# A change to a kernel

A Trainium2 kernel in raw Bass. Each change is traced through the code before it is run; then its result is given, and at the end why.

## The inputs

From the reference program:

~~~python
kernel_name = 'mk_flamingo_gated_d1_seqx_r4_4e5f4d'
~~~

The reference program's inputs, by name, type and shape:

~~~text
x: float32 [8, 256, 512]
ctx_2048: float32 [8, 256, 512]
mask_BxS2_bk0: bool [8, 256]
g_xattn: float32 [1]
g_ffn: float32 [1]
L0_ffn_w_router: float32 [8, 512]
L0_ffn_w_gate: float32 [8, 192, 512]
L0_ffn_w_up: float32 [8, 192, 512]
L0_ffn_w_down: float32 [8, 512, 192]
~~~

## The kernel

This version passes the check below. Parts that the changes do not touch are left out, as marked.

~~~python
import concourse.bass as bass
from concourse import mybir
from concourse.alu_op_type import AluOpType as ALU
from contextlib import ExitStack
B, S, D = 8, 256, 512
T = B * S
E, I = 8, 192
NTK = 16
NT = 39
NTP = 40
KC = 4
DW = 520
ROWS = T + 128
NU = 5 * E
NST = 8
SPLIT = [0, 1, 1] + [2] * 15 + [1] * 4
NUA = NU - 4
HOLD = [3, 5, 7, 9]
NXT = 7
EPS = 1e-5
RB = 6
SCALE = float(D) ** -0.5
def flamingo(nc, x, ctxn, ctxt, mask, gates, wr, wgu, wd1, wd2, cst, cstb, out):
    fp32 = mybir.dt.float32
    f32r = mybir.dt.float32r
    bf16 = mybir.dt.bfloat16
    i32 = mybir.dt.int32
    u32 = mybir.dt.uint32
    ACT = mybir.ActivationFunctionType
    AX = mybir.AxisListType
    x2s = nc.dram_tensor("x2s", [ROWS, DW], fp32, kind="Internal").ap()
    ctx = ExitStack()
    with ctx:
        def sb(name, shape, dt=fp32, where=None):
            return (where or ctx).enter_context(nc.sbuf_tensor(name, shape, dt))
        def pb(name):
            return ctx.enter_context(nc.psum_tensor(name, [128, 512], fp32))
        def sem(name):
            return ctx.enter_context(nc.semaphore(name))
        WGh = sb("WGh", [128, E, KC, 2 * I], f32r)
        WGl = sb("WGl", [128, E, KC, 2 * I], f32r)
        WD1h = sb("WD1h", [128, E, D], f32r)
        WD1l = sb("WD1l", [128, E, D], f32r)
        WD2 = sb("WD2", [128, E, D], f32r)
        WGhf = WGh[:].rearrange("p e k c -> p (e k c)")
        WGlf = WGl[:].rearrange("p e k c -> p (e k c)")
        CS = sb("CS", [128, 446])
        ident = CS[:, 0:128]
        io128 = CS[:, 128:256]
        tv = CS[:, 256:272]
        io8 = CS[:, 272:304].rearrange("p (i k e) -> p i k e", i=2, k=2)
        lte = CS[:, 320:336].rearrange("p (a e) -> p a e", a=2)
        lq = CS[:, 336:337]
        eq = CS[:, 337:338]
        rcol = CS[:, 338:339]
        eps2 = CS[:, 340:341]
        mhalf = CS[:, 341:342]
        io40 = CS[:, 342:382]
        ones64 = CS[:, 382:446]
        CB = sb("CB", [128, 272], bf16)
        tri = CB[:, 0:128]
        onesb = CB[:, 128:256]
        idb = CB[0:B, 256:264]
        ebr = CB[0:1, 264:272]
        WR = sb("WR", [128, KC, E])
        rs1 = sb("rs1", [128, 16])
        rs2 = sb("rs2", [128, 16])
        nb1 = sb("nb1", [128, 16])
        nb2 = sb("nb2", [128, 16])
        mv1 = sb("mv1", [128, 16, 2])
        mv2 = sb("mv2", [128, 16, 2])
        st = sb("st", [128, 2, 6])
        nmx = sb("nmx", [128, 16])
        rsum = sb("rsum", [128, 16])
        rinv = sb("rinv", [128, 16])
        GB = sb("GB", [128, 10])
        comb = sb("comb", [128, 16, E])
        Rn = sb("Rn", [128, 9, E], bf16)
        Rt = sb("Rt", [128, E], bf16)
        MS = sb("MS", [128, 8, 2, E], bf16)
        IXI = sb("IXI", [128, NTP], i32)
        ER = sb("ER", [1, NTP], i32)
        a = ExitStack()
        X = sb("X", [128, NXT, D], where=a)
        CT = sb("CT", [128, 2, KC, S], where=a)
        CX = sb("CX", [128, 2, 2, D], where=a)
        XL = sb("XL", [128, D], where=a)
        XLT = sb("XLT", [128, 2, KC, 128], where=a)
        P = sb("P", [128, 2, S], where=a)
        PT = sb("PT", [128, 2, 2, 128], where=a)
        Y2 = sb("Y2", [128, 2, D], where=a)
        Y2T = sb("Y2T", [128, KC, 128], where=a)
        WS = sb("WS", [128, 2, 512], where=a)
        TA = sb("TA", [128, 4, 128], f32r, where=a)
        TB = sb("TB", [128, 4, 128], f32r, where=a)
        Z = Y2[:].rearrange("p i d -> p (i d)")[:, 0:DW]
        mrow = sb("mrow", [B, S], mybir.dt.uint8, where=a)
        mbf = P[0:B, 0, :]
# ... lines 99 to 109 left out
        OH = sb("OH", [128, 2, 2, E], where=a)
        pc = sb("pc", [128, 2, 2, E], where=a)
        pr = sb("pr", [128, 2, 2, E], where=a)
        sl = sb("sl", [128, 2, 2], where=a)
        Qi = sb("Qi", [128, 2, 2], i32, where=a)
        rr = sb("rr", [128, 2, 2], where=a)
        nti = sb("nti", [128, E], i32, where=a)
        ntf = sb("ntf", [128, E], where=a)
        pn = sb("pn", [128, 2, E], where=a)
        sv = sb("sv", [128, 2], where=a)
        bad = sb("bad", [128, 1], where=a)
        jq = sb("jq", [128, 1], where=a)
        sel = sb("sel", [128, NTP], where=a)
        selE = sb("selE", [128, NTP, E], bf16, where=a)
        eq8 = lte[:, 1, :]
        Tsb = sb("Tsb", [128, 128], where=a)
        zz = P[:, 0, 0:NTP]
        a.close()
        b_ = ExitStack()
        NX = 6
        XG = sb("XG", [128, NX, DW], where=b_)
        XTh = sb("XTh", [128, 2, KC, 128], f32r, where=b_)
        XTl = sb("XTl", [128, 2, KC, 128], f32r, where=b_)
        SG = sb("SG", [128, 2, I], where=b_)
        H = sb("H", [128, 2, 256], where=b_)
        HTh = sb("HTh", [128, 2, 2, 128], f32r, where=b_)
        HTl = sb("HTl", [128, 2, 2, 128], f32r, where=b_)
        YT = sb("YT", [128, 3, D], where=b_)
        EJ = sb("EJ", [128, NTP, E], where=b_)
        cj8 = sb("cj8", [128, 2, E], where=b_)
        cj = sb("cj", [128, 4], where=b_)
        b_.close()
        A0, A1, S0, S1, PO, PL, PC, PTB = [pb(n) for n in ("A0", "A1", "S0", "S1", "PO", "PL", "PC", "PTB")]
        SC = [S0, S1]
        def LG(b):
            return PL if b < B - 1 else A0
        s_c = sem("s_c")
        s_m = sem("s_m")
        s_cb2 = sem("s_cb2")
        s_x = [sem(f"s_xb{i}") for i in range(NXT)]
        s_ct = [sem(f"s_ct{i}") for i in range(2)]
        s_cx = [sem(f"s_cx{i}") for i in range(2)]
        s_ws = [sem(f"s_ws{i}") for i in range(NST)]
        s_z = sem("s_z")
        s_zd = sem("s_zd")
        s_d = sem("s_d")
        s_gt = sem("s_gt")
# ... lines 157 to 188 left out
        s_cb = sem("s_cb")
        s_oh = sem("s_oh")
        s_tab = sem("s_tab")
        s_wh = sem("s_wh")
        s_wl = sem("s_wl")
        s_so = [sem(f"s_so{i}") for i in range(4)]
        s_sy = [sem(f"s_sy{i}") for i in range(2)]
        s_scb = sem("s_scb")
        s_cnt = sem("s_cnt")
        s_tsb = sem("s_tsb")
        s_sel = sem("s_sel")
        s_ixp = sem("s_ixp")
        s_ixi = sem("s_ixi")
        s_erp = sem("s_erp")
        s_er = sem("s_er")
        s_ejp = sem("s_ejp")
        s_ej = sem("s_ej")
        s_g = [sem(f"s_g{i}") for i in range(NX)]
        s_tx = sem("s_tx")
        s_xh = sem("s_xh")
        s_xlo = sem("s_xlo")
        s_gu = sem("s_gu")
        s_sg = sem("s_sg")
        s_h = sem("s_h")
        s_th = sem("s_th")
        s_hh = sem("s_hh")
        s_hl = sem("s_hl")
        s_dn = sem("s_dn")
        s_cj = sem("s_cj")
        s_y = sem("s_y")
        s_add = sem("s_add")
        block = ctx.enter_context(nc.Block())
        def part(u):
            return u // 5, (u % 5 if u < NU - 5 else (u - 1) % 5)
        def wunit(u):
            e, n = part(u)
            if n < 3:
                c = slice(1536 * e + 512 * n, 1536 * e + 512 * n + 512)
                return wgu[3 * e + n], WGlf[:, c].bitcast(fp32), WGhf[:, c], WGlf[:, c]
            if n == 4:
                return wd2[e], WS[:, e % 2, :], WD2[:, e, :], WD2[64:128, e, :]
            return wd1[e], WD1l[:, e, :].bitcast(fp32), WD1h[:, e, :], WD1l[:, e, :]
        def units(s):
            return range(*[min(NUA, sum(SPLIT[:max(0, n)])) for n in (s, s + 1)])
        STEPS = NTK + 9
        @block.sync
        def _(sp):
            def loadx(k):
                if k >= NXT:
                    sp.wait_ge(s_so[(k - NXT) % 4], 16 * ((k - NXT) // 4 + 1))
                    sp.wait_ge(s_y2, k - NXT + 1)
                sp.dma_start(X[:, k % NXT, :], x[k // 2][:, k % 2, :]).then_inc(s_x[k % NXT], 16)
            def loadct(b):
                if b >= 2:
                    sp.wait_ge(s_sc, 2 * (b - 1))
                sp.dma_start(CT[:, b % 2, :, :], ctxt[b]).then_inc(s_ct[b % 2], 16)
            def loadcx(b):
                if b >= 2:
                    sp.wait_ge(s_pv, 2 * (b - 1))
                sp.dma_start(CX[:, b % 2, :, :], ctxn[b]).then_inc(s_cx[b % 2], 16)
            def rows(to, k):
                return to[k // 2 * S:(k // 2 + 1) * S, :].rearrange("(p i) d -> p i d", i=2)[:, k % 2, :]
            def loadw(u):
                if part(u)[1] == 4 and u >= 10:
                    sp.wait_ge(s_wl, 5 * part(u)[0] - 5)
                sp.dma_start(wunit(u)[1], wunit(u)[0]).then_inc(s_ws[u % NST], 16)
            loadx(0)
            sp.dma_start(CS[:, :], cst).then_inc(s_c, 16)
            sp.dma_start(mrow[:], mask).then_inc(s_m, 16)
            sp.dma_start(gr[:, :], gates).then_inc(s_m, 16)
            sp.dma_start(CB[:, :], cstb).then_inc(s_cb2, 16)
            loadx(1)
            loadct(0)
            loadcx(0)
            loadx(2)
            sp.dma_start(WR[:, :, :], wr).then_inc(s_cb2, 16)
            loadx(3)
            loadct(1)
            loadcx(1)
            for u in units(1):
                loadw(u)
            for k in range(4, NXT):
                loadx(k)
            sp.wait_ge(s_z, 1)
            sp.dma_start(x2s[T:ROWS, :], Z).then_inc(s_zd, 16)
            sp.dma_start(out[T:ROWS, :], Z[:, 0:D]).then_inc(s_zd, 16)
            for s in range(STEPS + 2):
                if s % 2 == 1 and 2 <= (s + 1) // 2 < B:
                    loadct((s + 1) // 2)
                if s % 2 == 0 and 2 <= s // 2 < B:
                    loadcx(s // 2)
                if NXT <= s + 3 < NTK:
                    loadx(s + 3)
                for u in units(s + 2):
                    loadw(u)
                if s == NTK + 3:
                    for u in range(NUA, NU):
                        loadw(u)
                k = s - 4
                if 0 <= k < NTK:
                    sp.wait_ge(s_y2, k + 1)
                    sp.dma_start(rows(x2s, k)[:, 0:D], Y2[:, k % 2, :]).then_inc(s_sy[k % 2], 16)
                k = s - 3
                if 0 <= k < NTK:
                    sp.wait_ge(s_x2, k + 1)
                    sp.dma_start(rows(out, k), X[:, k % NXT, :]).then_inc(s_so[k % 4], 16)
                if s >= 9 and s % 2 == 1 and (s - 9) // 2 < B:
                    b = (s - 9) // 2
                    sp.wait_ge(s_cb, b + 1)
                    sp.dma_start(x2s[b * S:(b + 1) * S, D:DW].rearrange("(p i) d -> p i d", i=2),
                                 comb[:, 2 * b:2 * b + 2, :]).then_inc(s_scb, 16)
        @block.gpsimd
        def _(pool):
            pool.memset(Z, 0.0).then_inc(s_z, 1)
            pool.wait_ge(s_c, 16)
            last = [None]
            def settle():
                if last[0]:
                    pool.wait_ge(*last[0])
            def rstd(mv, k, rs, s_in, s_out):
                last[0] = (s_out, k + 1)
                pool.wait_ge(s_in, k + 1)
                pool.tensor_tensor(out=rs[:, k:k + 1], in0=mv[:, k, 1:2], in1=mhalf, op=ALU.pow).then_inc(s_out, 1)
            def lo(u):
                pool.wait_ge(s_wh, u + 1)
                _, raw, hi, low = wunit(u)
                half = part(u)[1] == 4
                p = slice(64, 128) if half else slice(0, 128)
                if half:
                    settle()
                pool.tensor_tensor(out=low, in0=raw[p], in1=hi[p].bitcast(fp32), op=ALU.subtract).then_inc(s_wl, 1)
                last[0] = (s_wl, u + 1)
                if half:
                    settle()
            rstd(mv1, 0, rs1, s_st1, s_rs1)
            rstd(mv1, 1, rs1, s_st1, s_rs1)
            for s in range(STEPS):
                if s != NTK + 2:
                    for u in units(s - 1)[0:1]:
                        lo(u)
                if 0 <= s - 3 < NTK:
                    rstd(mv2, s - 3, rs2, s_st2, s_rs2)
                for u in units(s - 1)[0 if s == NTK + 2 else 1:]:
                    lo(u)
                if s + 2 < NTK:
                    rstd(mv1, s + 2, rs1, s_st1, s_rs1)
            pool.wait_ge(s_ixi, 1)
            pool.wait_ge(s_zd, 32)
            pool.wait_ge(s_sy[0], 16 * 8)
            pool.wait_ge(s_sy[1], 16 * 8)
            pool.wait_ge(s_scb, 16 * 8)
            for i in range(4):
                pool.wait_ge(s_so[i], 16 * 4)
            def gather(j):
                if j >= NX:
                    pool.wait_ge(s_tx, j - NX + 1)
                    pool.wait_ge(s_cj, j - NX + 1)
                pool.indirect_dma_start(out=XG[:, j % NX, :], out_offset=None, in_=x2s,
                                        in_offset=bass.IndirectOffsetOnAxis(ap=IXI[:, j:j + 1], axis=0))\
                    .then_inc(s_g[j % NX], 16)
            for j in range(NX):
                gather(j)
            for j in range(NT):
                pool.wait_ge(s_y, j + 1)
                if j:
                    pool.wait_ge(s_add, 16 * j)
                pool.indirect_dma_start(out=out, out_offset=bass.IndirectOffsetOnAxis(ap=IXI[:, j:j + 1], axis=0),
                                        in_=YT[:, j % 3, :], in_offset=None, compute_op=ALU.add)\
                    .then_inc(s_add, 16)
                if j + NX < NT:
                    gather(j + NX)
                if j in HOLD:
                    lo(NUA + HOLD.index(j))
            pool.wait_ge(s_add, 16 * NT)
        @block.scalar
        def _(act):
            act.wait_ge(s_m, 32)
            act.activation(gt[:, :], gr[:, :], ACT.Tanh).then_inc(s_gt, 1)
            def ev1(k):
                act.wait_ge(s_t1, k + 1)
                if k >= 2:
                    act.wait_ge(s_sc, k - 1)
                act.activation(XLT[:, k % 2, :, :], A0[:, :].rearrange("p (k c) -> p k c", k=KC), ACT.Copy)\
                    .then_inc(s_xt, 1)
            def exp(k):
                act.wait_ge(s_mx, k + 1)
                if k >= 2:
                    act.wait_ge(s_tp, k - 1)
                act.activation(P[:, k % 2, :], SC[k % 2][:, 0:S], ACT.Exp, bias=nmx[:, k:k + 1], scale=SCALE,
                               accum_out=rsum[:, k:k + 1]).then_inc(s_ex, 1)
            def evp(k):
                act.wait_ge(s_tp, k + 1)
                if k >= 2:
                    act.wait_ge(s_pv, k - 1)
                act.activation(PT[:, k % 2, :, :], SC[k % 2][:, 256:512].rearrange("p (k c) -> p k c", k=2),
                               ACT.Copy).then_inc(s_pt, 1)
            def ev2(k):
                act.wait_ge(s_t2, k + 1)
                if k >= 1:
                    act.wait_ge(s_rt, k)
                act.activation(Y2T[:, :, :], A1[:, :].rearrange("p (k c) -> p k c", k=KC), ACT.Copy)\
                    .then_inc(s_y2t, 1)
            def xln(k):
                act.wait_ge(s_nb1, k + 1)
                if k:
                    act.wait_ge(s_t1, k)
                act.activation(XL[:, :], X[:, k % NXT, :], ACT.Identity, bias=nb1[:, k:k + 1],
                               scale=rs1[:, k:k + 1]).then_inc(s_xl, 1)
            def x2ln(k):
                act.wait_ge(s_nb2, k + 1)
                if k == 0:
                    act.wait_ge(s_zd, 32)
                if k >= 2:
                    act.wait_ge(s_t2, k - 1)
                    act.wait_ge(s_sy[k % 2], 16 * (k // 2))
                act.activation(Y2[:, k % 2, :], X[:, k % NXT, :], ACT.Identity, bias=nb2[:, k:k + 1],
                               scale=rs2[:, k:k + 1]).then_inc(s_y2, 1)
            def hi(u):
                act.wait_ge(s_ws[u % NST], 16 * (u // NST + 1))
                act.activation(wunit(u)[2], wunit(u)[1], ACT.Copy).then_inc(s_wh, 1)
            xln(0)
            for s in range(STEPS):
                if 0 <= s - 4 < NTK:
                    ev2(s - 4)
                if s < NTK:
                    ev1(s)
                if s + 1 < NTK:
# ... lines 416 to 432 left out
            act.wait_ge(s_ixi, 1)
            act.activation(EJ[:, :, :], PL[:, 0:NTP * E].rearrange("p (j e) -> p j e", e=E), ACT.Copy,
                           scale=GB[:, 8:9])\
                .then_inc(s_ej, 1)
            def xhi(j):
                act.wait_ge(s_tx, j + 1)
                if j >= 2:
                    act.wait_ge(s_gu, j - 1)
                act.activation(XTh[:, j % 2, :, :], (A0, A1)[j % 2][:, :].rearrange("p (k c) -> p k c", k=KC),
                               ACT.Copy).then_inc(s_xh, 1)
            def silu(j):
                act.wait_ge(s_gu, j + 1)
                if j >= 2:
                    act.wait_ge(s_h, j - 1)
                act.activation(SG[:, j % 2, :], SC[j % 2][:, 0:I], ACT.Silu).then_inc(s_sg, 1)
            def hhi(j):
                act.wait_ge(s_th, j + 1)
                if j >= 2:
                    act.wait_ge(s_dn, j - 1)
                act.activation(HTh[:, j % 2, :, :], (PC, PTB)[j % 2][:, 0:256].rearrange("p (k c) -> p k c", k=2),
                               ACT.Copy).then_inc(s_hh, 1)
            def yev(j):
                act.wait_ge(s_dn, j + 1)
                act.wait_ge(s_cj, j + 1)
                if j >= 3:
                    act.wait_ge(s_add, 16 * (j - 2))
                act.activation(YT[:, j % 3, :], (PO, PL)[j % 2][:, :], ACT.Copy, scale=cj[:, j % 4:j % 4 + 1])\
                    .then_inc(s_y, 1)
            xhi(0)
            for j in range(NT + 1):
                if j < NT:
                    silu(j)
                if j + 1 < NT:
                    xhi(j + 1)
                if j >= 1:
                    yev(j - 1)
                if j < NT:
                    hhi(j)
                if j + 1 in HOLD:
                    hi(NUA + HOLD.index(j + 1))
        @block.vector
        def _(dve):
            chain = [0]
            def link(ins):
                chain[0] += 1
                ins.then_inc(s_d, 1)
                dve.wait_ge(s_d, chain[0])
            dve.memset(MS[:, :, :, :], 0.0).then_inc(s_ms0, 1)
            dve.memset(Rn[:, 0, :], 0.0).then_inc(s_rn, 1)
            link(dve.memset(gv[:, :], 0.0))
            def mark(ins):
                chain[0] += 1
                ins.then_inc(s_d, 1)
                return chain[0]
            def need(n):
                dve.wait_ge(s_d, n)
            def stats(src, mv, k, s_out):
                n = mark(dve.bn_stats(st[:, k % 2, :], src))
                yield
                need(n)
                n = mark(dve.bn_aggr(mv[:, k, :], st[:, k % 2, :]))
                yield
                need(n)
                dve.tensor_scalar(mv[:, k, 1:2], mv[:, k, 1:2], EPS, None, ALU.add).then_inc(s_out, 1)
                yield
            def st1(k):
                dve.wait_ge(s_x[k % NXT], 16 * (k // NXT + 1))
                yield from stats(X[:, k % NXT, :], mv1, k, s_st1)
            def nbias(mv, rs, nb, k, s_in, s_out):
                dve.wait_ge(s_in, k + 1)
                dve.tensor_scalar(nb[:, k:k + 1], mv[:, k, 0:1], rs[:, k:k + 1], -1.0, ALU.mult, ALU.mult)\
                    .then_inc(s_out, 1)
                yield
            def rowmax(k):
                dve.wait_ge(s_sc, k + 1)
                n = mark(dve.reduce_max(nmx[:, k:k + 1], SC[k % 2][:, 0:S], AX.X))
                yield
                need(n)
                dve.tensor_scalar(nmx[:, k:k + 1], nmx[:, k:k + 1], -SCALE, None, ALU.mult).then_inc(s_mx, 1)
                yield
            done = {}
            def norm(k):
                if k == 0:
                    dve.wait_ge(s_gb, 1)
                    dve.tensor_copy(GB[:, :], PC[:, 0:10]).then_inc(s_gbc, 1)
                    dve.wait_ge(s_gbc, 1)
                dve.wait_ge(s_ex, k + 1)
                n = mark(dve.reciprocal(rinv[:, k:k + 1], rsum[:, k:k + 1]))
                yield
                need(n)
                n = mark(dve.tensor_tensor(rinv[:, k:k + 1], rinv[:, k:k + 1], GB[:, k // 2:k // 2 + 1], ALU.mult))
                done[k] = n
                yield
            def x2(k):
                need(done[k])
                dve.wait_ge(s_pv, k + 1)
                xt = X[:, k % NXT, :]
                dve.scalar_tensor_tensor(out=xt, in0=PO[:, :], scalar=rinv[:, k:k + 1], in1=xt,
                                         op0=ALU.mult, op1=ALU.add).then_inc(s_x2, 1)
                yield
                dve.wait_ge(s_x2, k + 1)
                yield from stats(xt, mv2, k, s_st2)
            def top2(b):
                dve.wait_ge(s_rt, 2 * b + 2)
                for i in range(2):
                    n = mark(dve.max(out=mx[:, i, :], in_=LG(b)[:, 8 * i:8 * i + 8]))
                    yield
                need(n)
# ... lines 541 to 550 left out
            def ranks(b):
                dve.wait_ge(s_lc, b + 1)
                n = mark(dve.tensor_tensor(OH[:, :, :, :], io8,
                                           ix[:, :, 0:2].unsqueeze(3).to_broadcast([128, 2, 2, E]), ALU.is_equal))
                yield
                need(n)
                dve.tensor_tensor(MS[:, b, :, :], OH[:, :, 0, :], OH[:, :, 1, :], ALU.add).then_inc(s_ms, 1)
                yield
                if b >= RB:
                    return
                dve.wait_ge(s_ms, b + 1)
                dve.wait_ge(s_rn, b + 1)
                n = mark(dve.tensor_tensor(Rt[:, :], Rn[:, b, :], MS[:, b, 0, :], ALU.add))
                yield
                need(n)
                dve.tensor_tensor(Rn[:, b + 1, :], Rt[:, :], MS[:, b, 1, :], ALU.add).then_inc(s_rn, 1)
                yield
            def slots(b):
                dve.wait_ge(s_cum, b + 1)
                dve.tensor_tensor(pr[:, :, :, :], OH[:, :, :, :],
                                  PC[:, 0:16].rearrange("p (i e) -> p i e", i=2).unsqueeze(2)
                                  .to_broadcast([128, 2, 2, E]), ALU.mult).then_inc(s_cr, 1)
                yield
                dve.wait_ge(s_cr, b + 1)
                n = mark(dve.reduce_sum(sl[:, :, :], pr[:, :, :, :], AX.X))
                yield
                need(n)
                n = mark(dve.tensor_scalar(Qi[:, :, :], sl[:, :, :], 1.0 / 128, -0.49609375, ALU.mult, ALU.add))
                yield
                need(n)
# ... lines 581 to 585 left out
                dve.tensor_tensor(TA[:, :, :], io128.unsqueeze(1).to_broadcast([128, 4, 128]),
                                  Qi[:, :, :].rearrange("p i k -> p (i k)").unsqueeze(2).to_broadcast([128, 4, 128]),
                                  ALU.is_equal)
                yield
                need(n)
                for i in range(2):
                    for k in range(2):
                        dve.tensor_scalar(TB[:, 2 * i + k, :], io128, rr[:, i, k:k + 1],
                                          tv[:, 2 * b + i:2 * b + i + 1], ALU.is_equal, ALU.mult).then_inc(s_oh, 1)
                        yield
            def coefs(b):
                dve.wait_ge(s_e2, b + 1)
                n = mark(dve.tensor_scalar(den[:, :, :], e2[:, :, :], 1.0, None, ALU.add))
                yield
                need(n)
                n = mark(dve.reciprocal(cc[:, :, 0:1], den[:, :, :]))
                yield
                need(n)
                n = mark(dve.tensor_tensor(cc[:, :, 1:2], cc[:, :, 0:1], e2[:, :, :], ALU.mult))
                yield
                need(n)
                n = mark(dve.tensor_tensor(pc[:, :, :, :], OH[:, :, :, :],
                                           cc[:, :, :].unsqueeze(3).to_broadcast([128, 2, 2, E]), ALU.mult))
                yield
                need(n)
                dve.tensor_tensor(comb[:, 2 * b:2 * b + 2, :], pc[:, :, 0, :], pc[:, :, 1, :], ALU.add)\
                    .then_inc(s_cb, 1)
                yield
            def tiles():
                dve.wait_ge(s_cnt, 1)
                n = mark(dve.tensor_scalar(nti[:, :], PL[:, 0:8], 1.0 / 128, 0.49609375, ALU.mult, ALU.add))
                yield
                need(n)
# ... lines 619 to 621 left out
                n = mark(dve.tensor_tensor(pn[:, :, :], lte, ntf[:, :].unsqueeze(1).to_broadcast([128, 2, E]),
                                           ALU.mult))
                yield
                need(n)
                n = mark(dve.reduce_sum(sv[:, :], pn[:, :, :], AX.X))
                yield
                need(n)
                n = mark(dve.tensor_scalar(bad[:, :], sv[:, 1:2], lq, 1000.0, ALU.is_le, ALU.mult))
                yield
                need(n)
                n = mark(dve.scalar_tensor_tensor(out=jq[:, :], in0=sv[:, 0:1], scalar=lq, in1=bad[:, :],
                                                  op0=ALU.add, op1=ALU.add))
                yield
                need(n)
                dve.tensor_scalar(sel[:, :], io40, jq[:, 0:1], None, ALU.is_equal).then_inc(s_sel, 1)
                yield
            def braid(p, q):
                for _ in p:
                    next(q, None)
                    yield
                yield from q
            def queue(*parts):
                for p in parts:
                    yield from p
            side = []
            def weave(main, every):
                def step():
                    while side:
                        if next(side[0], side) is not side:
                            return
                        side.pop(0)
# ... lines 653 to 662 left out
            dve.wait_ge(s_m, 32)
            link(dve.tensor_scalar(mbf, mrow[:, :], 1e30, -1e30, ALU.mult, ALU.add))
            for _ in nbias(mv1, rs1, nb1, 0, s_rs1, s_nb1):
                pass
            link(dve.tensor_reduce(va[:, :], mrow[:, :], AX.X, ALU.max))
            dve.tensor_scalar(mb[:, :], mbf, va[:, 0:1], None, ALU.mult).then_inc(s_mb, 1)
            dve.wait_ge(s_gt, 1)
            link(dve.tensor_scalar(gv[:, 0:8], ident[0:B, 0:B], va[:, 0:1], gt[:, 0:1], ALU.mult, ALU.mult))
            dve.tensor_scalar(gv[:, 8:9], ident[0:B, 0:1], gt[:, 1:2], None, ALU.mult).then_inc(s_gv, 1)
            for _ in queue(st1(1), nbias(mv1, rs1, nb1, 1, s_rs1, s_nb1)):
                pass
# ... lines 674 to 691 left out
                if s >= 6 and s % 2 == 0 and (s - 6) // 2 < B - 1:
                    side.append(ranks((s - 6) // 2))
                if s == 2 * B + 4:
                    side.append(braid(slots(B - 2), queue(top2(B - 1), braid(ranks(B - 1), coefs(B - 1)))))
                if s >= 7 and s % 2 == 1 and (s - 7) // 2 < B - 1:
                    side.append(coefs((s - 7) // 2))
                if s == 2 * B + 6:
                    side[:] = [braid(queue(*side), tiles())]
                weave(queue(*main), (s >= NTK) + (s >= NTK + 3))
            dve.wait_ge(s_sel, 1)
            dve.tensor_tensor(selE[:, :, :], sel[:, :].unsqueeze(2).to_broadcast([128, NTP, E]),
                              eq8.unsqueeze(1).to_broadcast([128, NTP, E]), ALU.mult).then_inc(s_sel, 1)
            dve.wait_ge(s_tab, B)
            dve.tensor_copy(Tsb[:, :], PTB[:, 0:128]).then_inc(s_sel, 1)
            dve.wait_ge(s_ixp, 1)
            link(dve.tensor_scalar(zz, PC[:, 0:NTP], 0.0, rcol, ALU.is_equal, ALU.mult))
            dve.scalar_tensor_tensor(out=IXI[:, :], in0=PC[:, 0:NTP], scalar=float(T), in1=zz,
                                     op0=ALU.add, op1=ALU.add).then_inc(s_ixi, 1)
            dve.wait_ge(s_erp, 1)
            dve.tensor_copy(ER[:, :], PO[0:1, 0:NTP]).then_inc(s_er, 1)
            dve.wait_ge(s_ej, 1)
            def xlo(j):
                dve.wait_ge(s_xh, j + 1)
                dve.tensor_tensor(XTl[:, j % 2, :, :], (A0, A1)[j % 2][:, :].rearrange("p (k c) -> p k c", k=KC),
                                  XTh[:, j % 2, :, :].bitcast(fp32), ALU.subtract).then_inc(s_xlo, 1)
            def mul(j):
                dve.wait_ge(s_sg, j + 1)
                if j >= 2:
                    dve.wait_ge(s_th, j - 1)
                dve.tensor_tensor(H[:, j % 2, 0:I], SG[:, j % 2, :], SC[j % 2][:, I:2 * I], ALU.mult)
                dve.tensor_tensor(H[:, j % 2, I:256], SG[:, j % 2, 128:I], SC[j % 2][:, I + 128:2 * I], ALU.mult)\
                    .then_inc(s_h, 1)
            def hlo(j):
                dve.wait_ge(s_hh, j + 1)
                dve.tensor_tensor(HTl[:, j % 2, :, :],
                                  (PC, PTB)[j % 2][:, 0:256].rearrange("p (k c) -> p k c", k=2),
                                  HTh[:, j % 2, :, :].bitcast(fp32), ALU.subtract).then_inc(s_hl, 1)
            def coef(j):
                if j >= 4:
                    dve.wait_ge(s_y, j - 3)
                link(dve.tensor_tensor(cj8[:, j % 2, :], XG[:, j % NX, D:DW], EJ[:, j, :], ALU.mult))
                dve.reduce_sum(cj[:, j % 4:j % 4 + 1], cj8[:, j % 2, :], AX.X).then_inc(s_cj, 1)
            xlo(0)
            for j in range(NT):
                mul(j)
                if j + 1 < NT:
                    xlo(j + 1)
                dve.wait_ge(s_g[j % NX], 16 * (j // NX + 1))
# ... lines 740 to 742 left out
        def _(pe):
            def warm(n, m=CB[:, 0:128]):
                for _ in range(n):
                    pe.matmul(S0[:, 0:128], m, m, start=True, stop=True)
            def t1(k):
                pe.wait_ge(s_xl, k + 1)
                if k:
                    pe.wait_ge(s_xt, k)
                for c in range(KC):
                    m = pe.transpose(A0[:, 128 * c:128 * c + 128], XL[:, 128 * c:128 * c + 128], ident)
                m.then_inc(s_t1, 1)
            def tp(k):
                pe.wait_ge(s_ex, k + 1)
                for c in range(2):
                    m = pe.transpose(SC[k % 2][:, 256 + 128 * c:384 + 128 * c],
                                     P[:, k % 2, 128 * c:128 * c + 128], ident)
                m.then_inc(s_tp, 1)
            def score(k):
                b = k // 2
                pe.wait_ge(s_xt, k + 1)
                pe.wait_ge(s_ct[b % 2], 16 * (b // 2 + 1))
                if k >= 2:
                    pe.wait_ge(s_pt, k - 1)
                pe.matmul(SC[k % 2][:, 0:S], idb[:, b:b + 1].to_broadcast([B, 128]), mb[:, :], start=True, stop=False)
                for c in range(KC):
                    m = pe.matmul(SC[k % 2][:, 0:S], XLT[:, k % 2, c, :], CT[:, b % 2, c, :],
                                  start=False, stop=(c == KC - 1))
                m.then_inc(s_sc, 1)
            def pv(k):
                b = k // 2
                pe.wait_ge(s_pt, k + 1)
                pe.wait_ge(s_cx[b % 2], 16 * (b // 2 + 1))
                if k:
                    pe.wait_ge(s_x2, k)
                for c in range(2):
                    m = pe.matmul(PO[:, :], PT[:, k % 2, c, :], CX[:, b % 2, c, :], start=(c == 0), stop=(c == 1))
                m.then_inc(s_pv, 1)
            def t2(k):
                pe.wait_ge(s_y2, k + 1)
                if k:
                    pe.wait_ge(s_y2t, k)
                for c in range(KC):
                    m = pe.transpose(A1[:, 128 * c:128 * c + 128], Y2[:, k % 2, 128 * c:128 * c + 128], ident)
                m.then_inc(s_t2, 1)
            def rt(k):
                pe.wait_ge(s_y2t, k + 1)
                b, i = k // 2, k % 2
                if b == B - 1:
                    pe.wait_ge(s_xt, NTK)
                elif i == 0 and b:
                    pe.wait_ge(s_lc, b)
                for c in range(KC):
                    m = pe.matmul(LG(b)[:, 8 * i:8 * i + 8], Y2T[:, c, :], WR[:, c, :], start=(c == 0), stop=(c == KC - 1))
                m.then_inc(s_rt, 1)
            def cum(b):
# ... lines 798 to 803 left out
                for i in range(2):
                    o = PC[:, 8 * i:8 * i + 8]
                    pe.matmul(o, tri, MS[:, b, i, :], start=True, stop=False)
                    pe.matmul(o, onesb[0:1, :], ebr, start=False, stop=False)
# ... lines 808 to 813 left out
            def tab(b):
                for n in range(4):
                    pe.wait_ge(s_oh, 4 * b + n + 1)
                    m = pe.matmul(PTB[:, 0:128], TA[:, n, :], TB[:, n, :], start=(b == 0 and n == 0),
                                  stop=(b == B - 1 and n == 3))
                m.then_inc(s_tab, 1)
            zeros = MS[:, :, :, :].rearrange("p b i e -> p (b i e)")
            pe.wait_ge(s_ms0, 1)
            pe.wait_ge(s_c, 16)
            for s in range(STEPS):
                if s < NTK:
                    t1(s)
                if s == 0:
                    warm(20, zeros)
                if 0 <= s - 2 < NTK:
                    tp(s - 2)
# ... lines 830 to 834 left out
                if s == 1:
                    pe.wait_ge(s_gv, 1)
                    for h in range(2):
                        m = pe.matmul(PC[64 * h:64 * h + 64, 0:10], ones64[0:B, :], gv[:, :], start=True, stop=True)
                    m.then_inc(s_gb, 1)
                late = s >= NTK
# ... lines 841 to 855 left out
                if s == 2 * B + 5:
                    pe.wait_ge(s_ms, B)
                    pe.wait_ge(s_lc, B - 1)
                    for t in range(2 * RB, 2 * B):
                        pe.matmul(PL[:, 0:8], onesb, MS[:, t // 2, t % 2, :], start=(t == 2 * RB), stop=False)
                    pe.matmul(PL[:, 0:8], onesb, Rn[:, RB, :], start=False, stop=True).then_inc(s_cnt, 1)
                if s >= 9 and s % 2 == 1 and (s - 9) // 2 < B:
                    if s == 2 * B + 7:
                        pe.wait_ge(s_sel, 1)
                        pe.wait_ge(s_x2, NTK)
                        pe.matmul(PO[0:1, 0:NTP], eq, sel[:, :], start=True, stop=True).then_inc(s_erp, 1)
                    tab((s - 9) // 2)
            pe.wait_ge(s_sel, 3)
            pe.matmul(PC[:, 0:NTP], Tsb[:, :], sel[:, :], start=True, stop=True).then_inc(s_ixp, 1)
            pe.matmul(PL[:, 0:NTP * E], onesb, selE[:, :, :].rearrange("p j e -> p (j e)"), start=True, stop=True)\
                .then_inc(s_ejp, 1)
            warm(32)
            pe.wait_ge(s_er, 1)
            pe.wait_ge(s_wl, NUA)
            pe.wait_ge(s_ixi, 1)
            def expert(j):
                return pe.value_load(ER[0:1, j:j + 1], min_val=0, max_val=E - 1)
            def tx(j):
                pe.wait_ge(s_g[j % NX], 16 * (j // NX + 1))
                if j >= 2:
                    pe.wait_ge(s_xlo, j - 1)
                for c in range(KC):
                    m = pe.transpose((A0, A1)[j % 2][:, 128 * c:128 * c + 128],
                                     XG[:, j % NX, 128 * c:128 * c + 128], ident)
                m.then_inc(s_tx, 1)
            def gu(j, e):
                if j >= 2:
                    pe.wait_ge(s_h, j - 1)
                o = SC[j % 2][:, 0:2 * I]
                pe.wait_ge(s_xh, j + 1)
                for c in range(KC):
                    pe.matmul(o, XTh[:, j % 2, c, :], WGh[:, bass.ds(e, 1), c, :], start=(c == 0), stop=False)
                    pe.matmul(o, XTh[:, j % 2, c, :], WGl[:, bass.ds(e, 1), c, :], start=False, stop=False)
                pe.wait_ge(s_xlo, j + 1)
                for c in range(KC):
                    m = pe.matmul(o, XTl[:, j % 2, c, :], WGh[:, bass.ds(e, 1), c, :], start=False, stop=(c == KC - 1))
                m.then_inc(s_gu, 1)
            def th(j):
                pe.wait_ge(s_h, j + 1)
                if j >= 2:
                    pe.wait_ge(s_hl, j - 1)
                o = (PC, PTB)[j % 2]
                for c in range(2):
                    m = pe.transpose(o[:, 128 * c:128 * c + 128], H[:, j % 2, 128 * c:128 * c + 128], ident)
                m.then_inc(s_th, 1)
            def down(j, e):
                o = (PO, PL)[j % 2][:, :]
                if j >= 2:
                    pe.wait_ge(s_y, j - 1)
# ... lines 910 to 919 left out
            tx(0)
            prev, e = None, expert(0)
            for j in range(NT + 1):
                if j == NTK:
                    pe.wait_ge(s_wl, NU)
                if j < NT:
                    gu(j, e)
                    nxt = expert(j + 1) if j + 1 < NT else None
                if j + 1 < NT:
                    tx(j + 1)
                if j >= 1:
                    down(j - 1, prev)
                if j < NT:
                    th(j)
                    prev, e = e, nxt
def _consts():
    import numpy as np
    c = np.zeros((128, 446), np.float32)
    p = np.arange(128)
    c[:, 0:128] = np.eye(128)
    c[:, 128:256] = p[None, :]
    for k in range(16):
        c[:, 256 + k] = (k // 2) * 256 + 2 * p + k % 2 - 2048
    c[:, 272:304] = np.tile(np.arange(8), 4)[None, :]
    c[:, 320:328] = np.arange(8)[None, :] < (p // 16)[:, None]
    c[:, 328:336] = np.arange(8)[None, :] == (p // 16)[:, None]
    c[:, 336] = p % 16
    c[:, 337] = p // 16
    c[:, 338] = p
    c[:, 341] = -0.5
    c[:, 342:382] = np.arange(40)[None, :]
    c[:, 382:446] = 1.0
    return c
def kernel(**inputs):
    import numpy as np
    import concourse.bacc as bacc
    from concourse.bass_utils import run_bass_kernel_spmd
    g = {k: np.asarray(v) for k, v in inputs.items()}
    x = np.ascontiguousarray(g["x"].reshape(B, 128, 2, D))
    ctx = g["ctx_2048"].reshape(B, 128, 2, D)
    ctxn = np.ascontiguousarray(ctx)
    ctxt = np.ascontiguousarray(ctx.reshape(B, 128, 2, KC, 128).transpose(0, 4, 3, 2, 1).reshape(B, 128, KC, S))
    mask = np.ascontiguousarray(g["mask_BxS2_bk0"].reshape(B, 128, 2).transpose(0, 2, 1))
    gates = np.concatenate([g["g_xattn"].reshape(1, 1), g["g_ffn"].reshape(1, 1)], axis=1)
    gates = np.ascontiguousarray(np.repeat(gates, B, axis=0))
    wr = np.ascontiguousarray(g["L0_ffn_w_router"].reshape(E, KC, 128).transpose(2, 1, 0))
    wgu = np.concatenate([g["L0_ffn_w_gate"], g["L0_ffn_w_up"]], axis=1)
    wgu = wgu.reshape(E, 2 * I, KC, 128).transpose(3, 0, 2, 1).reshape(128, 24, 512)
    wgu = np.ascontiguousarray(wgu.transpose(1, 0, 2))
    wd = g["L0_ffn_w_down"].transpose(0, 2, 1)
    wd1 = np.ascontiguousarray(wd[:, 0:128, :])
    wd2 = np.ascontiguousarray(np.concatenate([wd[:, 128:192, :], wd[:, 128:192, :]], axis=1))
    cb = np.zeros((128, 272), np.float32)
    cb[:, 0:128] = np.triu(np.ones((128, 128)), 1)
    cb[:, 128:256] = 1.0
    cb[0:8, 256:264] = np.eye(8)
    cb[0, 264:272] = np.arange(8) * 2048
    bf = mybir.dt.np(mybir.dt.bfloat16)
    arrays = {
        "x": x, "ctxn": ctxn, "ctxt": ctxt, "mask": mask.reshape(B, S), "gates": gates, "wr": wr,
        "wgu": wgu, "wd1": wd1, "wd2": wd2, "cst": _consts(), "cstb": cb.astype(bf),
    }
    nc = bacc.Bacc("TRN2", target_bir_lowering=False, num_devices=1)
    feed, args = {}, []
    for name, v in arrays.items():
        feed[f"in_{name}"] = v
        args.append(nc.dram_tensor(f"in_{name}", v.shape, mybir.dt.from_np(v.dtype), kind="ExternalInput").ap())
    args.append(nc.dram_tensor("out_0", (ROWS, D), mybir.dt.float32, kind="ExternalOutput").ap())
    flamingo(nc, *args)
    r = run_bass_kernel_spmd(nc, [feed], core_ids=[0])
    return r.results[0]["out_0"][0:T].reshape(B, S, D)
~~~

## The check

Each version is built for the chip and then run in the instruction-level simulator with its race detector on. The run must end, and the outputs must be finite and agree with the reference within bounds. A version can fail by a data race, a semaphore race, a deadlock, NaN or inf, wrong values, a read of memory that it has not written, or a refusal by the build. The simulator fills memory that was never written with NaN and refuses most reads of bytes that still belong to an earlier tile.

## Change 1, to the kernel above

~~~diff
--- before.py
+++ after.py
@@ -351,7 +351,7 @@
             for j in range(NT):
                 pool.wait_ge(s_y, j + 1)
                 if j:
-                    pool.wait_ge(s_add, 16 * j)
+                    pool.wait_ge(s_add, 16 * max(1, j - 1))
                 pool.indirect_dma_start(out=out, out_offset=bass.IndirectOffsetOnAxis(ap=IXI[:, j:j + 1], axis=0),
                                         in_=YT[:, j % 3, :], in_offset=None, compute_op=ALU.add)\
                     .then_inc(s_add, 16)
~~~

### Trace

1. The diff has one hunk, in the gpsimd scatter loop. For `j >= 1`, the wait before the accumulating scatter changes from `s_add >= 16 * j` to `s_add >= 16 * max(1, j - 1)`. It touches semaphore `s_add`, the DRAM tensor `out`, the source slots `YT[:, j % 3, :]` and the indices `IXI[:, j:j + 1]`. No shape, bank or allocation changes.

2. Values by trip:
   - j=0: no wait, before and after.
   - j=1: 16, unchanged.
   - j=2: 16 (was 32).
   - j=3: 32 (was 48).
   - j=20: 304 (was 320).
   - j=38: 592 (was 608).
   - The final wait is `pool.wait_ge(s_add, 16 * NT)` = 624, which is the sum of 39 increments of 16. All targets are reachable and none is larger than before, so no deadlock comes from this hunk.

3. Is scatter 2 ordered after scatter 1 by anything else?
   - At j=1 the pool waits for 16, which only scatter 0 can supply, then issues scatter 1.
   - At j=2 it waits for `s_y >= 3` and `s_add >= 16`. The second is already true.
   - `s_y` 3 comes from `yev(2)`. It waits for `s_dn` 3, `s_cj` 3 and, by `if j >= 3`, nothing on `s_add`. Nothing there depends on scatter 1.
   - Between the scatters, `gather(7)` waits for `s_tx` and `s_cj` 2, neither of which comes from a scatter.
   - Scatter 2 can therefore be issued with scatter 1 in flight.

4. Does the shared gpsimd queue order them? The Trainium skill's DMA page says that two DMAs through the same engine are not ordered: descriptors start in order, but a later one may proceed before an earlier write has landed. It adds that an accumulating DMA reads its destination and writes it later, so another accumulate in between is lost unless the earlier semaphore is waited on. Queue order does not close this.

5. Do the two scatters touch the same bytes?
   - Both name `out=out`, the whole `[ROWS, D]` tensor with a runtime row offset. From the instruction alone the ranges coincide.
   - By actual rows, tiles of one expert carry different tokens. Tiles of two experts may share a token, because each token has two choices and `OH` has two entries per token.
   - Empty table entries become `rcol` plus T, because `zz` is `(PC == 0) * rcol` and `IXI` adds `float(T)`. Padding in partition p always goes to row 2048+p.
   - Two neighbouring tiles with padding on the same partition both read and write that row. NT is 39, while 4096 assignments fill 32 full tiles plus partial ones, so trailing tiles may be padding throughout. In that case scatters 37 and 38 hit identical rows.
   - The old `16 * j` was the only line separating these accumulates. This is an unordered read-modify-write of `out`.

6. Would the values be wrong? Padding rows lie at 2048 and above, and the host returns `[0:T]`. A collision there does not reach the result. A token shared by adjacent tiles of different experts could lose an addend, but that depends on timing and routing. Wrong values are possible but weaker than the race.

7. Does the count itself stay sound?
   - Scatters 1 and 2 both add to `s_add` while in flight.
   - At j=3 the wait is for 32, and 16 is already present. The remaining 16 can come from scatter 1, from scatter 2, or from parts of both, as the same page warns for two DMAs on one semaphore.
   - `yev(4)` also waits for `16 * (4 - 2)` = 32 before rewriting `YT` slot 1, which scatter 1 reads. If scatter 2 supplies part of the count, that overwrite is not ordered either.
   - `yev(3)` waits for 16, supplied by scatter 0 alone, so slot 0 is safe.
   - This is a real semaphore ambiguity, first used at the value 32.

8. Other consumers are the gathers, which read `x2s` and not `out`, with their own `s_g[j % NX]`. The plain stores to `out` are all awaited by `s_so` and `s_zd` before the loop. `lo(...)` on HOLD trips works on weights only. These stay closed.

9. Ranking. The unordered pair of accumulating accesses to `out` exists as soon as scatter 2 is issued at j=2, before any ambiguous wait. The ambiguous wait for 32 comes afterwards, at j=3 or in `yev(4)`. If the detector compares only the actual rows, tiles 1 and 2 may be disjoint and the semaphore race would come first. If it takes the declared range of the indirect destination, the data race comes first. The forecast is a data race on `out`, with a semaphore race as the close alternative.

Verdict before the run: it fails with a data race (chance of passing: 8 in 100).

### Result

The version failed with a semaphore race.

~~~text
SemaphoreRace: Pool (I-463) waits for semaphore $197 s_add >= 32, which can be met by Pool (I-444) (incremented it to 32) and also by Pool (I-454) (incremented it to 48): on hardware the wait may pass after either.
~~~

## Trying a fix

Step 7 found this. Pool's wait I-463 is the j=3 wait for `s_add` 32; I-444 is scatter 1 and I-454 is scatter 2. A repair needs one semaphore per scatter in flight, also for `yev`'s wait and the final wait.

~~~diff
--- before.py
+++ after.py
@@ -217,5 +217,5 @@
         s_cj = sem("s_cj")
         s_y = sem("s_y")
-        s_add = sem("s_add")
+        s_add = [sem(f"s_add{i}") for i in range(2)]
         block = ctx.enter_context(nc.Block())
         def part(u):
@@ -352,13 +352,15 @@
                 pool.wait_ge(s_y, j + 1)
                 if j:
-                    pool.wait_ge(s_add, 16 * max(1, j - 1))
+                    m = max(0, j - 2)
+                    pool.wait_ge(s_add[m % 2], 16 * (m // 2 + 1))
                 pool.indirect_dma_start(out=out, out_offset=bass.IndirectOffsetOnAxis(ap=IXI[:, j:j + 1], axis=0),
                                         in_=YT[:, j % 3, :], in_offset=None, compute_op=ALU.add)\
-                    .then_inc(s_add, 16)
+                    .then_inc(s_add[j % 2], 16)
                 if j + NX < NT:
                     gather(j + NX)
                 if j in HOLD:
                     lo(NUA + HOLD.index(j))
-            pool.wait_ge(s_add, 16 * NT)
+            pool.wait_ge(s_add[0], 16 * ((NT + 1) // 2))
+            pool.wait_ge(s_add[1], 16 * (NT // 2))
         @block.scalar
         def _(act):
@@ -456,5 +458,5 @@
                 act.wait_ge(s_cj, j + 1)
                 if j >= 3:
-                    act.wait_ge(s_add, 16 * (j - 2))
+                    act.wait_ge(s_add[(j - 3) % 2], 16 * ((j - 3) // 2 + 1))
                 act.activation(YT[:, j % 3, :], (PO, PL)[j % 2][:, :], ACT.Copy, scale=cj[:, j % 4:j % 4 + 1])\
                     .then_inc(s_y, 1)
~~~

Scatter j is issued after scatter j-2 completes, and they share a semaphore, so every wait has one source. `yev(j)` waits for scatter j-3, and scatter j-1 adds only after it. The totals are 320 and 304, at the cost of one more semaphore. The main risk is a data race on `out` that the first fault hid: neighbouring scatters still overlap and may share rows, where an addend could be lost on the chip. Chance of passing: 60 in 100.

The patched version failed with a data race.

~~~text
RaceCondition: Single-core race (core 0)
READ(out_0) without proper synchronization with prior op WRITE(out_0) that updates s_add1 to 288, but this READ only waited on s_add1 >= 272. Both are SDMA packets (numbered per (queue, engine) ring, over the whole run, in the order their producers registered them): prior is packet #74 on SWDGE queue 0 (qPoolDynamic) engine 0; current is packet #75 on SWDGE queue 0 (qPoolDynamic) engine 0: same ring (engine 0), but no packet from #74 up to (not including) #75 carries DMB, and a bit on the later packet itself orders nothing before it. Remedy: DMB on the earlier packet (or one between them) if t [cut]
[cut]
~~~

### A second try, on top of the first

The semaphore race is gone; the data race it hid now shows, as step 5 foresaw. `s_add1` reaches 288 = 16 * 18 with the eighteenth odd scatter, j=35. The current READ waited only for 272, from j=33, so it is likely scatter 36's accumulating read. The wait before scatter 36 names scatter 34 on the other semaphore, so packets #74 and #75 are unordered although both are on engine 0. The 4096 assignments fill at least 32 tiles, so any tile from 32 on may be all padding, and its rows 2048+p repeat those of its neighbour's padding. The change's `j - 1` set this off. Each scatter from 32 on has to wait for both scatters before it; 32 is the first index at which this tail can begin.

~~~diff
--- before.py
+++ after.py
@@ -352,6 +352,6 @@
                 pool.wait_ge(s_y, j + 1)
                 if j:
-                    m = max(0, j - 2)
-                    pool.wait_ge(s_add[m % 2], 16 * (m // 2 + 1))
+                    for m in range(max(0, j - 2), j if j >= 2 * T // 128 else max(1, j - 1)):
+                        pool.wait_ge(s_add[m % 2], 16 * (m // 2 + 1))
                 pool.indirect_dma_start(out=out, out_offset=bass.IndirectOffsetOnAxis(ap=IXI[:, j:j + 1], axis=0),
                                         in_=YT[:, j % 3, :], in_offset=None, compute_op=ALU.add)\
~~~

Scatters 32 to 38 now run one after another, so their shared padding rows are safe, while scatters 2 to 31 keep the overlap. Waiting for j-2 as well keeps both counts exact across the switch at 32. The remaining risk depends on the routing: neighbouring tiles below 32 must share no row, which an expert of only one tile could break. The message names a late pair, which suggests that the earlier pairs are disjoint for these inputs. Chance of passing: 80 in 100.

The patched version passed the check.

The detector reports no race on these inputs; it proves nothing for other routings, and the patched version was not run on a chip. Per-parity semaphores cure the ambiguous count. Waiting for both predecessors gives up the overlap from scatter 32 on, also between neighbours that share no row. Below 32, scatters of different experts still overlap, so a routing that gives them a common row needs a fence there too.

## Why change 1 failed

The first rule comes from the message, and the Trainium skill's DMA page agrees: two DMAs in flight on one semaphore can fill each other's counts, so each in-flight slot needs its own where a wait counts fewer than all of them. Before the change, `pool.wait_ge(s_add, 16 * j)` kept one scatter in flight, so every threshold had one meaning.

The runs showed a second fault, which that same line had kept away. An accumulating scatter reads its destination and writes it later, so two that name one row need a completion wait between them, even on one ring: there a read after an earlier write is not ordered. The printed part of the message fits scatters 35 and 36, late in the loop, where tiles can be all padding and rows 2048+p repeat; it prints no row, so the shared padding is inferred.

A chip would be exposed to harm (not run): in the failing version `yev(4)` also waits for 32 and may overwrite `YT` slot 1 while scatter 1 still reads it, and a token shared by overlapping scatters may lose an addend.

The trace in hindsight. Step 7 found the exact wait, value and pair. Step 9 went wrong by ranking it below a data race on `out`. It rested on step 5's "From the instruction alone the ranges coincide", never tested against how the checker treats an indirect destination, and left that point as an "if".

The printed code favoured the other order. `s_add >= 32` at j=3 is ambiguous on every routing, whereas a real overlap of scatters 1 and 2 needs a shared token or shared padding. With 4096 assignments over 8 experts, averaging 512 or four tiles each, tiles 1 and 2 likely belong to one expert and name distinct tokens. The patched version passed with scatters 1 and 2 still unordered, so the checker does not reject every overlapping pair of whole-`out` ranges.

Step 5 also miscounts: 4096 assignments are 32 tiles' worth in all, so when some tiles are partial fewer than 32 are full. That slip does not bear on the verdict. Its warning about trailing tiles was sound: the data race was real, but it lay near the end of the loop and not at j=2.

To carry over. When a wait on a shared DMA semaphore is relaxed so that two DMAs may be in flight, check every later threshold for increments that either DMA can supply. Rank that certain ambiguity above a data overlap that depends on runtime indices, but repair both.
